# A change to a kernel

A Trainium2 kernel in Tile for eight cores. Each change is traced through the code before it is run; then its result is given, and at the end why.

## The inputs

From the reference program:

~~~python
kernel_name = 'mk_macaron_d1_jaxref_r8_32adeb'
~~~

The reference program's inputs, by name, type and shape, before any split over the cores:

~~~text
L0_attn_x: bfloat16 [16, 256, 128]
L0_attn_Wq: bfloat16 [128, 128]
L0_attn_Wk: bfloat16 [128, 128]
L0_attn_Wv: bfloat16 [128, 128]
L0_attn_Wo: bfloat16 [128, 128]
L0_ffn_Wg: bfloat16 [128, 8]
L0_ffn_W1: bfloat16 [8, 128, 512]
L0_ffn_b1: bfloat16 [8, 512]
L0_ffn_W2: bfloat16 [8, 512, 128]
L0_ffn_b2: bfloat16 [8, 128]
~~~

## The kernel

This version passes the check below.

~~~python
import numpy as np
from concourse import mybir
ALU = mybir.AluOpType
ACTF = mybir.ActivationFunctionType
AX = mybir.AxisListType
F32 = mybir.dt.float32
BF16 = mybir.dt.bfloat16
E, D, F, H, DK, S = 8, 128, 512, 16, 8, 256
SHIFT = 0.25
def input_shard_spec():
    return {"L0_attn_x": (("core_a", "core_b", "hbm"), None, None)}
def _rope_tables():
    pos = np.arange(S, dtype=np.float32)
    rates = np.float32(10000.0) ** (-(2.0 * np.arange(DK // 2, dtype=np.float32)) / DK)
    ang = pos[:, None] * rates[None, :].astype(np.float32)
    pair = (np.arange(D) % DK) // 2
    t = np.stack([np.cos(ang)[:, pair].T, np.sin(ang)[:, pair].T], axis=1)
    return np.ascontiguousarray(t.astype(np.float32))
def kernel(tc, ins, outs):
    nc = tc.nc
    x, out = ins["L0_attn_x"], outs[0]
    rope_d = nc.inline_tensor(_rope_tables(), name="rope_tables")
    km = np.zeros((128, 4), np.float32)
    km[np.arange(128), (np.arange(128) // DK) % 4] = 1.0
    km_d = nc.inline_tensor(km, name="head_rows")
    tie_d = nc.inline_tensor(
        np.broadcast_to(-2e-7 * np.arange(E, dtype=np.float32), (128, 2, E)).copy(), name="tie_order"
    )
    with (
        tc.sbuf_pool(name="const", bufs=1) as cp,
        tc.sbuf_pool(name="work", bufs=2) as wp,
        tc.sbuf_pool(name="hid", bufs=3) as hp,
        tc.psum_pool(name="ps", bufs=2) as pp,
    ):
        xt = [cp.tile([128, 2, D], BF16, name=f"x{s}") for s in range(2)]
        for s in range(2):
            nc.sync.dma_start(out=xt[s][:], in_=x[s].rearrange("(t p) d -> p t d", p=128))
        w1r = cp.tile([128, E, F], BF16, name="w1r")
        w1p = cp.tile([128, E, 4, 128], BF16, name="w1p")
        w2 = cp.tile([128, E, 4, D], BF16, name="w2")
        W1, W2 = ins["L0_ffn_W1"], ins["L0_ffn_W2"]
        wg16 = cp.tile([128, E], BF16, name="wg16")
        nc.scalar.dma_start(out=wg16[:], in_=ins["L0_ffn_Wg"][:, :])
        b1 = cp.tile([1, E * F], BF16, name="b1")
        nc.scalar.dma_start(out=b1[:], in_=ins["L0_ffn_b1"][:, :].flatten().unsqueeze(0))
        for a, b in ((0, 1), (1, 2), (2, 4), (4, 8)):
            nc.sync.dma_start(out=w1r[:, a:b, :], in_=W1[a:b].rearrange("e d f -> d e f"))
        for a, b in ((0, 2), (2, 4), (4, 8)):
            nc.scalar.dma_start(out=w2[:, a:b], in_=W2[a:b].rearrange("e (p c) d -> p e c d", c=4))
        watt = cp.tile([128, 4, 128], BF16, name="watt")
        for i, n in enumerate(("Wq", "Wk", "Wv", "Wo")):
            nc.sync.dma_start(out=watt[:, i, :], in_=ins["L0_attn_" + n][:, :])
        rope = cp.tile([128, 2, S], F32, name="rope")
        nc.sync.dma_start(out=rope[:], in_=rope_d[:, :, :])
        kmask = cp.tile([128, 4], F32, name="kmask")
        nc.sync.dma_start(out=kmask[:], in_=km_d[:, :])
        tie = cp.tile([128, 2, E], F32, name="tie")
        nc.sync.dma_start(out=tie[:], in_=tie_d[:, :, :])
        b2 = cp.tile([E, D], BF16, name="b2")
        nc.sync.dma_start(out=b2[:], in_=ins["L0_ffn_b2"][:, :])
        id32 = cp.tile([128, 128], F32, name="id32")
        idb = cp.tile([128, 128], BF16, name="idb")
        cen = cp.tile([128, 128], BF16, name="cen")
        caus = cp.tile([128, 128], BF16, name="caus")
        brow = cp.tile([1, 128], BF16, name="brow")
        nhalf = cp.tile([128, 2], F32, name="nhalf")
        wg = cp.tile([128, E], F32, name="wg")
        vaug = [cp.tile([128, 2, H, DK + 1], BF16, name=f"vaug{s}") for s in range(2)]
        nc.gpsimd.memset(nhalf[:], -0.5)
        nc.gpsimd.memset(id32[:], 0.0)
        nc.gpsimd.affine_select(out=id32[:], in_=id32[:], compare_op=ALU.not_equal, fill=1.0, base=0,
                                pattern=[[-1, 128]], channel_multiplier=1)
        nc.gpsimd.memset(cen[:], -1.0 / 128)
        nc.gpsimd.affine_select(out=cen[:], in_=cen[:], compare_op=ALU.not_equal, fill=127.0 / 128, base=0,
                                pattern=[[-1, 128]], channel_multiplier=1)
        nc.gpsimd.memset(brow[:], 1.0 / (128 * SHIFT))
        nc.gpsimd.tensor_copy(out=idb[:], in_=id32[:])
        nc.gpsimd.memset(caus[:], 1.0)
        nc.gpsimd.affine_select(out=caus[:], in_=caus[:], compare_op=ALU.is_ge, fill=0.0, base=0,
                                pattern=[[1, 128]], channel_multiplier=-1)
        for s in range(2):
            nc.gpsimd.memset(vaug[s][:], 1.0)
        nc.vector.tensor_copy(out=wg[:], in_=wg16[:])
        def ln_stats(src):
            st = wp.tile([128, 2, 6], F32, tag="st", name="st")
            mv = wp.tile([128, 2, 2], F32, tag="mv", name="mv")
            ve = wp.tile([128, 2], F32, tag="ve", name="ve")
            rs = wp.tile([128, 2], F32, tag="rs", name="rs")
            for t in range(2):
                nc.vector.bn_stats(out=st[:, t, :], in_=src[:, t, :])
            for t in range(2):
                nc.vector.bn_aggr(out=mv[:, t, :], in_=st[:, t, :])
            nc.vector.tensor_scalar(out=ve[:], in0=mv[:, :, 1], scalar1=1e-5, scalar2=None, op0=ALU.add)
            nc.gpsimd.tensor_tensor(out=rs[:], in0=ve[:], in1=nhalf[:], op=ALU.pow)
            return mv, rs
        def normalize(dst, src, mv, rs):
            for t in range(2):
                nc.vector.tensor_scalar(out=dst[:, t, :], in0=src[:, t, :], scalar1=mv[:, t, 0:1],
                                        scalar2=rs[:, t:t + 1], op0=ALU.subtract, op1=ALU.mult)
        def ffn_front(src):
            mv, rs = ln_stats(src)
            xn = wp.tile([128, 2, D], F32, tag="xn32", name="xn32")
            normalize(xn, src, mv, rs)
            tp = pp.tile([128, 2, 128], F32, tag="m", name="tp")
            for t in range(2):
                nc.tensor.transpose(tp[:, t, :], xn[:, t, :], id32[:])
            xT = wp.tile([128, 2, 128], BF16, tag="xT", name="xT")
            nc.scalar.activation(xT[:], tp[:], ACTF.Identity, bias=SHIFT)
            xT32 = wp.tile([128, 2, 128], F32, tag="xT32", name="xT32")
            nc.vector.tensor_copy(out=xT32[:], in_=tp[:])
            lg = pp.tile([128, 2, E], F32, tag="m", name="lg")
            for t in range(2):
                nc.tensor.matmul(lg[:, t, :], lhsT=xT32[:, t, :], rhs=wg[:], start=True, stop=True)
            l = wp.tile([128, 2, E], F32, tag="l", name="l")
            nc.vector.tensor_tensor(out=l[:], in0=lg[:], in1=tie[:], op=ALU.add)
            m8 = wp.tile([128, 2, 8], F32, tag="m8", name="m8")
            for t in range(2):
                nc.vector.max(out=m8[:, t, :], in_=l[:, t, :])
            sg = wp.tile([128, 2, E], F32, tag="sg", name="sg")
            nc.scalar.activation(sg[:], l[:], ACTF.Tanh, scale=0.5)
            nc.vector.tensor_scalar(out=sg[:], in0=sg[:], scalar1=0.25, scalar2=0.25, op0=ALU.mult, op1=ALU.add)
            g = wp.tile([128, 2, E], F32, tag="g", name="g")
            for t in range(2):
                nc.vector.scalar_tensor_tensor(out=g[:, t, :], in0=l[:, t, :], scalar=m8[:, t, 1:2],
                                               in1=sg[:, t, :], op0=ALU.is_ge, op1=ALU.mult)
            gp = pp.tile([E, 2, 128], F32, tag="m", name="gp")
            for t in range(2):
                nc.tensor.transpose(gp[:, t, :], g[:, t, :], id32[:])
            gT = wp.tile([E, 2, 128], BF16, tag="gT", name="gT")
            nc.vector.tensor_copy(out=gT[:], in_=gp[:])
            bp = pp.tile([128, 2, D], F32, tag="m", name="bp")
            for t in range(2):
                nc.tensor.matmul(bp[:, t, :], lhsT=gT[:, t, :], rhs=b2[:], start=True, stop=True)
            acc = wp.tile([128, 2, D], F32, tag="acc", name="acc")
            nc.vector.tensor_tensor(out=acc[:], in0=bp[:], in1=src[:], op=ALU.add)
            return xT, g, acc
        def prep_w1(e):
            ps = pp.tile([128, F], F32, tag="m", name="w1ps")
            nc.tensor.matmul(ps[:], lhsT=cen[:], rhs=w1r[:, e, :], start=True, stop=False)
            nc.tensor.matmul(ps[:], lhsT=brow[:], rhs=b1[:, e * F:(e + 1) * F], start=False, stop=True)
            src = ps[:].rearrange("d (p c) -> d c p", c=4)
            if e % 2 == 0:
                nc.scalar.copy(out=w1p[:, e], in_=src)
            else:
                nc.vector.tensor_copy(out=w1p[:, e], in_=src)
        def ffn_experts(front, dst, prep=False):
            xT, g, acc = front
            for e in range(E):
                if prep:
                    prep_w1(e)
                hps = pp.tile([128, 4, 2 * 128], F32, tag="h", name="hps")
                for c in range(4):
                    nc.tensor.matmul(hps[:, c, :], lhsT=w1p[:, e, c, :], rhs=xT[:], start=True, stop=True)
                h = hp.tile([128, 4, 2, 128], BF16, tag="h", name="h")
                nc.scalar.activation(h[:], hps[:], ACTF.Gelu_apprx_tanh)
                y = pp.tile([128, 2, D], F32, tag="y", name="y")
                for t in range(2):
                    for c in range(4):
                        nc.tensor.matmul(y[:, t, :], lhsT=h[:, c, t, :], rhs=w2[:, e, c, :],
                                         start=(c == 0), stop=(c == 3))
                for t in range(2):
                    o = acc if e < E - 1 else dst
                    nc.vector.scalar_tensor_tensor(out=o[:, t, :], in0=y[:, t, :], scalar=g[:, t, e:e + 1],
                                                   in1=acc[:, t, :], op0=ALU.mult, op1=ALU.add)
        def attn_front(src, s):
            mv, rs = ln_stats(src)
            xn = wp.tile([128, 2, D], BF16, tag="xn16", name="xn16")
            normalize(xn, src, mv, rs)
            tp = pp.tile([128, 2, 128], BF16, tag="m", name="tpb")
            for t in range(2):
                nc.tensor.transpose(tp[:, t, :], xn[:, t, :], idb[:])
            xT = wp.tile([128, 2, 128], BF16, tag="xTa", name="xTa")
            nc.vector.tensor_copy(out=xT[:], in_=tp[:])
            qk = wp.tile([128, 2, S], BF16, tag="qk", name="qk")
            for i in range(2):
                ps = pp.tile([128, 2, S], F32, tag="m", name="qkps")
                nc.tensor.matmul(ps[:, 0, :], lhsT=wT[:, i, :], rhs=xT[:], start=True, stop=True)
                nc.tensor.matmul(ps[:, 1, :], lhsT=wR[:, i, :], rhs=xT[:], start=True, stop=True)
                tmp = wp.tile([128, 2, S], BF16 if False else F32, tag="rt", name="rt")
                nc.vector.tensor_tensor(out=tmp[:], in0=ps[:], in1=rope[:], op=ALU.mult)
                nc.gpsimd.tensor_tensor(out=qk[:, i, :], in0=tmp[:, 0, :], in1=tmp[:, 1, :], op=ALU.add)
            kz = wp.tile([128, 4, S], BF16, tag="kz", name="kz")
            for j in range(4):
                nc.vector.tensor_scalar(out=kz[:, j, :], in0=qk[:, 1, :], scalar1=kmask[:, j:j + 1], scalar2=None,
                                        op0=ALU.mult)
            vp = pp.tile([128, 2, H, DK], F32, tag="m", name="vp")
            for t in range(2):
                nc.tensor.matmul(vp[:, t], lhsT=xT[:, t, :], rhs=wT[:, 2, :], start=True, stop=True)
            nc.vector.tensor_copy(out=vaug[s][:, :, :, 0:DK], in_=vp[:])
            return qk, kz
        def attn_scores(front, s):
            qk, kz = front
            o = pp.tile([128, 2, H, DK + 1], F32, tag="y", name="o")
            for w in range(8):
                j, r0 = w // 2, 2 * (w % 2)
                sp = pp.tile([128, 2, 512], F32, tag="h", name="sp")
                for i in range(2):
                    rows = slice(32 * (r0 + i), 32 * (r0 + i) + 32)
                    nc.tensor.matmul(sp[:, i, 0:256], lhsT=kz[rows, j, 0:128], rhs=qk[rows, 0, 0:256],
                                     start=True, stop=True)
                    nc.tensor.matmul(sp[:, i, 256:384], lhsT=kz[rows, j, 128:256], rhs=qk[rows, 0, 128:256],
                                     start=True, stop=True)
                p = hp.tile([128, 2, 3, 128], BF16, tag="p", name="p")
                nc.scalar.activation(p[:], sp[:, :, 0:384], ACTF.Exp, scale=float(DK) ** -0.5)
                for i in range(2):
                    nc.vector.tensor_tensor(out=p[:, i, 0::2, :], in0=p[:, i, 0::2, :],
                                            in1=caus[:].unsqueeze(1).broadcast_to([128, 2, 128]), op=ALU.mult)
                for i in range(2):
                    h = 4 * (r0 + i) + j
                    nc.tensor.matmul(o[:, 0, h, :], lhsT=p[:, i, 0, :], rhs=vaug[s][:, 0, h, :], start=True, stop=True)
                    nc.tensor.matmul(o[:, 1, h, :], lhsT=p[:, i, 1, :], rhs=vaug[s][:, 0, h, :], start=True, stop=False)
                    nc.tensor.matmul(o[:, 1, h, :], lhsT=p[:, i, 2, :], rhs=vaug[s][:, 1, h, :], start=False, stop=True)
            return o
        def attn_back(o, src):
            rc = wp.tile([128, 2, H], F32, tag="rc", name="rc")
            nc.vector.reciprocal(out=rc[:], in_=o[:, :, :, DK])
            on = wp.tile([128, 2, H, DK], BF16, tag="on", name="on")
            for t in range(2):
                nc.vector.tensor_tensor(out=on[:, t], in0=o[:, t, :, 0:DK],
                                        in1=rc[:, t].unsqueeze(2).broadcast_to([128, H, DK]), op=ALU.mult)
            tp = pp.tile([128, 2, 128], BF16, tag="m", name="otp")
            for t in range(2):
                nc.tensor.transpose(tp[:, t, :], on[:, t].rearrange("p h k -> p (h k)"), idb[:])
            oT = wp.tile([128, 2, 128], BF16, tag="oT", name="oT")
            nc.vector.tensor_copy(out=oT[:], in_=tp[:])
            ps = pp.tile([128, 2, D], F32, tag="m", name="aops")
            for t in range(2):
                nc.tensor.matmul(ps[:, t, :], lhsT=oT[:, t, :], rhs=wT[:, 3, :], start=True, stop=True)
            x2 = wp.tile([128, 2, D], F32, tag="x2", name="x2")
            nc.vector.tensor_tensor(out=x2[:], in0=ps[:], in1=src[:], op=ALU.add)
            return x2
        f1 = [ffn_front(xt[s]) for s in range(2)]
        x1 = [wp.tile([128, 2, D], F32, tag="x1", name=f"x1_{s}") for s in range(2)]
        ffn_experts(f1[0], x1[0], prep=True)
        wT = cp.tile([128, 4, 128], BF16, name="wT")
        wR = cp.tile([128, 2, 128], BF16, name="wR")
        wtp = pp.tile([128, 4, 128], BF16, tag="m", name="wtp")
        for i in range(4):
            nc.tensor.transpose(wtp[:, i, :], watt[:, i, :], idb[:])
        nc.vector.tensor_copy(out=wT[:], in_=wtp[:])
        nc.gpsimd.tensor_scalar(out=wR[:, :, 0::2], in0=wT[:, 0:2, 1::2], scalar1=-1.0, scalar2=None, op0=ALU.mult)
        nc.gpsimd.tensor_copy(out=wR[:, :, 1::2], in_=wT[:, 0:2, 0::2])
        ffn_experts(f1[1], x1[1])
        af = [None, None]
        af[0] = attn_front(x1[0], 0)
        x2 = [None, None]
        o0 = attn_scores(af[0], 0)
        af[1] = attn_front(x1[1], 1)
        x2[0] = attn_back(o0, x1[0])
        o1 = attn_scores(af[1], 1)
        f2 = [None, None]
        f2[0] = ffn_front(x2[0])
        x2[1] = attn_back(o1, x1[1])
        res = cp.tile([128, 2, 2, D], BF16, name="res")
        ffn_experts(f2[0], res[:, 0])
        f2[1] = ffn_front(x2[1])
        ffn_experts(f2[1], res[:, 1])
        every = cp.tile([128, 8, 4 * D], BF16, name="every")
        mine = res[:].rearrange("p s t d -> p (s t d)")
        with tc.collective(replica_groups=[list(range(8))], shared_outs=[every[:]], sems=1) as cc:
            (recv,) = cc.sems
            cc.remote_dma_broadcast_einops(every[:], mine, remote_sem=recv, repeat="R p f -> S p R f")
            cc.wait_inc(recv, 16, acquire=[every[:]])
        nc.sync.dma_start(
            out=out.rearrange("(r s) (t p) d -> p r (s t) d", r=8, p=128),
            in_=every[:].rearrange("p r (q d) -> p r q d", d=D),
        )
~~~

## The check

Each version is built for the chip and then run in the instruction-level simulator with its race detector on. The run must end, and the outputs must be finite and agree with the reference within bounds. A version can fail by a data race, a semaphore race, a deadlock, NaN or inf, wrong values, a read of memory that it has not written, or a refusal by the build. The simulator fills memory that was never written with NaN and refuses most reads of bytes that still belong to an earlier tile. Tile gives a tile its slot at its first write; tiles of one tag take their slots in the order in which the code first writes them, while other ready work may be reordered; a deadlock over slots is found when the kernel is built. The race detector takes semaphore waits and drains, with what follows from them, as order. Queue order serves between TensorE's matmuls and transposes, except in the row-tile case below; on another engine it does not order a compute instruction's write after an earlier compute instruction's read, whatever the distance. It also counts as data races, when nothing orders them, two engines on one PSUM bank and 32-partition quadrant, reads included; two matmuls from different row tiles of one tiling mode into one bank and quadrant; and two Pool instructions in which different Q7 cores both read or both write the same 16 partitions, the cores being counted from each operand's start partition. A wait on an engine's compute instruction covers its earlier compute instructions. Most reads of SBUF or PSUM bytes last written under another tensor's name are refused, padding included.

## Change 1, to the kernel above

~~~diff
--- before.py
+++ after.py
@@ -2,7 +2,6 @@
 from concourse import mybir
 ALU = mybir.AluOpType
 ACTF = mybir.ActivationFunctionType
-AX = mybir.AxisListType
 F32 = mybir.dt.float32
 BF16 = mybir.dt.bfloat16
 E, D, F, H, DK, S = 8, 128, 512, 16, 8, 256
@@ -16,48 +15,70 @@
     pair = (np.arange(D) % DK) // 2
     t = np.stack([np.cos(ang)[:, pair].T, np.sin(ang)[:, pair].T], axis=1)
     return np.ascontiguousarray(t.astype(np.float32))
+class Weave:
+    def __init__(self):
+        self.now, self.tasks = 0, []
+    def add(self, gen, after=0):
+        self.tasks.append([self.now + after, gen])
+    def tick(self):
+        self.now += 1
+        for t in list(self.tasks):
+            while t[0] <= self.now:
+                try:
+                    t[0] = self.now + (next(t[1]) or 0)
+                except StopIteration:
+                    self.tasks.remove(t)
+                    break
+    def run(self, stream):
+        for _ in stream:
+            self.tick()
+    def drain(self):
+        while self.tasks:
+            self.tick()
 def kernel(tc, ins, outs):
     nc = tc.nc
     x, out = ins["L0_attn_x"], outs[0]
     rope_d = nc.inline_tensor(_rope_tables(), name="rope_tables")
     km = np.zeros((128, 4), np.float32)
     km[np.arange(128), (np.arange(128) // DK) % 4] = 1.0
-    km_d = nc.inline_tensor(km, name="head_rows")
-    tie_d = nc.inline_tensor(
-        np.broadcast_to(-2e-7 * np.arange(E, dtype=np.float32), (128, 2, E)).copy(), name="tie_order"
-    )
+    tie = np.broadcast_to(-2e-7 * np.arange(E, dtype=np.float32), (128, E))
+    small_d = nc.inline_tensor(np.concatenate([km, tie], axis=1).astype(np.float32), name="small_tables")
     with (
         tc.sbuf_pool(name="const", bufs=1) as cp,
         tc.sbuf_pool(name="work", bufs=2) as wp,
-        tc.sbuf_pool(name="hid", bufs=3) as hp,
-        tc.psum_pool(name="ps", bufs=2) as pp,
+        tc.sbuf_pool(name="hid", bufs=4) as hp,
+        tc.psum_pool(name="psh", bufs=1) as ph,
+        tc.psum_pool(name="psy", bufs=2) as py,
+        tc.psum_pool(name="psm", bufs=2) as pm,
+        tc.manual_schedule(),
     ):
-        xt = [cp.tile([128, 2, D], BF16, name=f"x{s}") for s in range(2)]
-        for s in range(2):
-            nc.sync.dma_start(out=xt[s][:], in_=x[s].rearrange("(t p) d -> p t d", p=128))
+        xt = cp.tile([128, 4, D], BF16, name="xt")
         w1r = cp.tile([128, E, F], BF16, name="w1r")
+        b1r = cp.tile([1, E * F], BF16, name="b1r")
         w1p = cp.tile([128, E, 4, 128], BF16, name="w1p")
         w2 = cp.tile([128, E, 4, D], BF16, name="w2")
-        W1, W2 = ins["L0_ffn_W1"], ins["L0_ffn_W2"]
         wg16 = cp.tile([128, E], BF16, name="wg16")
+        small = cp.tile([128, 4 + E], F32, name="small")
+        b2 = cp.tile([E, D], BF16, name="b2")
+        watt = cp.tile([128, 4, 128], BF16, name="watt")
+        rope = cp.tile([128, 2, S], F32, name="rope")
+        W1, W2, B1 = ins["L0_ffn_W1"], ins["L0_ffn_W2"], ins["L0_ffn_b1"]
+        def load_w1(q, a, b):
+            q.dma_start(out=w1r[:, a:b, :], in_=W1[a:b].rearrange("e d f -> d e f"))
+        def load_w2(q, a, b):
+            q.dma_start(out=w2[:, a:b], in_=W2[a:b].rearrange("e (p c) d -> p e c d", c=4))
+        xv = x.rearrange("s (t p) d -> p (s t) d", p=128)
+        nc.sync.dma_start(out=xt[:, 0:2], in_=xv[:, 0:2])
         nc.scalar.dma_start(out=wg16[:], in_=ins["L0_ffn_Wg"][:, :])
-        b1 = cp.tile([1, E * F], BF16, name="b1")
-        nc.scalar.dma_start(out=b1[:], in_=ins["L0_ffn_b1"][:, :].flatten().unsqueeze(0))
-        for a, b in ((0, 1), (1, 2), (2, 4), (4, 8)):
-            nc.sync.dma_start(out=w1r[:, a:b, :], in_=W1[a:b].rearrange("e d f -> d e f"))
-        for a, b in ((0, 2), (2, 4), (4, 8)):
-            nc.scalar.dma_start(out=w2[:, a:b], in_=W2[a:b].rearrange("e (p c) d -> p e c d", c=4))
-        watt = cp.tile([128, 4, 128], BF16, name="watt")
-        for i, n in enumerate(("Wq", "Wk", "Wv", "Wo")):
-            nc.sync.dma_start(out=watt[:, i, :], in_=ins["L0_attn_" + n][:, :])
-        rope = cp.tile([128, 2, S], F32, name="rope")
-        nc.sync.dma_start(out=rope[:], in_=rope_d[:, :, :])
-        kmask = cp.tile([128, 4], F32, name="kmask")
-        nc.sync.dma_start(out=kmask[:], in_=km_d[:, :])
-        tie = cp.tile([128, 2, E], F32, name="tie")
-        nc.sync.dma_start(out=tie[:], in_=tie_d[:, :, :])
-        b2 = cp.tile([E, D], BF16, name="b2")
-        nc.sync.dma_start(out=b2[:], in_=ins["L0_ffn_b2"][:, :])
+        nc.gpsimd.dma_start(out=b1r[:], in_=B1[:, :].flatten().unsqueeze(0))
+        load_w1(nc.sync, 0, 1)
+        nc.scalar.dma_start(out=small[:], in_=small_d[:, :])
+        load_w1(nc.sync, 1, 2)
+        load_w2(nc.scalar, 0, 2)
+        load_w1(nc.sync, 2, 4)
+        nc.sync.dma_start(out=xt[:, 2:4], in_=xv[:, 2:4])
+        load_w1(nc.sync, 4, 8)
+        nc.scalar.dma_start(out=b2[:], in_=ins["L0_ffn_b2"][:, :])
         id32 = cp.tile([128, 128], F32, name="id32")
         idb = cp.tile([128, 128], BF16, name="idb")
         cen = cp.tile([128, 128], BF16, name="cen")
@@ -65,6 +86,7 @@
         brow = cp.tile([1, 128], BF16, name="brow")
         nhalf = cp.tile([128, 2], F32, name="nhalf")
         wg = cp.tile([128, E], F32, name="wg")
+        dum = cp.tile([128, 1], F32, name="dum")
         vaug = [cp.tile([128, 2, H, DK + 1], BF16, name=f"vaug{s}") for s in range(2)]
         nc.gpsimd.memset(nhalf[:], -0.5)
         nc.gpsimd.memset(id32[:], 0.0)
@@ -73,127 +95,167 @@
         nc.gpsimd.memset(cen[:], -1.0 / 128)
         nc.gpsimd.affine_select(out=cen[:], in_=cen[:], compare_op=ALU.not_equal, fill=127.0 / 128, base=0,
                                 pattern=[[-1, 128]], channel_multiplier=1)
-        nc.gpsimd.memset(brow[:], 1.0 / (128 * SHIFT))
-        nc.gpsimd.tensor_copy(out=idb[:], in_=id32[:])
-        nc.gpsimd.memset(caus[:], 1.0)
-        nc.gpsimd.affine_select(out=caus[:], in_=caus[:], compare_op=ALU.is_ge, fill=0.0, base=0,
-                                pattern=[[1, 128]], channel_multiplier=-1)
-        for s in range(2):
-            nc.gpsimd.memset(vaug[s][:], 1.0)
-        nc.vector.tensor_copy(out=wg[:], in_=wg16[:])
-        def ln_stats(src):
-            st = wp.tile([128, 2, 6], F32, tag="st", name="st")
-            mv = wp.tile([128, 2, 2], F32, tag="mv", name="mv")
-            ve = wp.tile([128, 2], F32, tag="ve", name="ve")
-            rs = wp.tile([128, 2], F32, tag="rs", name="rs")
-            for t in range(2):
+        nc.vector.memset(brow[:], 1.0 / (128 * SHIFT))
+        nc.vector.memset(dum[:], 0.0)
+        nc.scalar.activation(dum[:], dum[:], ACTF.Gelu_apprx_tanh)
+        def late_constants():
+            nc.gpsimd.tensor_copy(out=idb[:], in_=id32[:])
+            nc.gpsimd.memset(caus[:], 1.0)
+            nc.gpsimd.affine_select(out=caus[:], in_=caus[:], compare_op=ALU.is_ge, fill=0.0, base=0,
+                                    pattern=[[1, 128]], channel_multiplier=-1)
+            for s in range(2):
+                nc.gpsimd.memset(vaug[s][:], 1.0)
+        def ln_stats(src, n):
+            st = wp.tile([128, n, 6], F32, tag="st", name="st")
+            mv = wp.tile([128, n, 2], F32, tag=f"mv{n}", name="mv", bufs=3)
+            ve = wp.tile([128, n], F32, tag=f"ve{n}", name="ve")
+            rs = wp.tile([128, n], F32, tag=f"rs{n}", name="rs", bufs=3)
+            for t in range(n):
                 nc.vector.bn_stats(out=st[:, t, :], in_=src[:, t, :])
-            for t in range(2):
+            for t in range(n):
                 nc.vector.bn_aggr(out=mv[:, t, :], in_=st[:, t, :])
             nc.vector.tensor_scalar(out=ve[:], in0=mv[:, :, 1], scalar1=1e-5, scalar2=None, op0=ALU.add)
-            nc.gpsimd.tensor_tensor(out=rs[:], in0=ve[:], in1=nhalf[:], op=ALU.pow)
+            nc.gpsimd.tensor_tensor(out=rs[:], in0=ve[:], in1=nhalf[:, 0:n], op=ALU.pow)
             return mv, rs
-        def normalize(dst, src, mv, rs):
-            for t in range(2):
+        def normalize(dst, src, mv, rs, n):
+            for t in range(n):
                 nc.vector.tensor_scalar(out=dst[:, t, :], in0=src[:, t, :], scalar1=mv[:, t, 0:1],
                                         scalar2=rs[:, t:t + 1], op0=ALU.subtract, op1=ALU.mult)
-        def ffn_front(src):
-            mv, rs = ln_stats(src)
-            xn = wp.tile([128, 2, D], F32, tag="xn32", name="xn32")
-            normalize(xn, src, mv, rs)
-            tp = pp.tile([128, 2, 128], F32, tag="m", name="tp")
-            for t in range(2):
-                nc.tensor.transpose(tp[:, t, :], xn[:, t, :], id32[:])
-            xT = wp.tile([128, 2, 128], BF16, tag="xT", name="xT")
+        def ffn_front(src, f, evac=None):
+            f["src"] = src[:, 0, :]
+            f["acc"] = wp.tile([128, D], F32, tag="acc", name="acc", bufs=3)
+            mv, rs = ln_stats(src, 1)
+            yield 2
+            xn = wp.tile([128, 1, D], F32, tag="xn32", name="xn32")
+            normalize(xn, src, mv, rs, 1)
+            yield 1
+            tp = pm.tile([128, 128], F32, tag="m", name="tp")
+            nc.tensor.transpose(tp[:], xn[:, 0, :], id32[:])
+            yield 1
+            xT = f["xT"] = wp.tile([128, 128], BF16, tag="xT", name="xT", bufs=3)
             nc.scalar.activation(xT[:], tp[:], ACTF.Identity, bias=SHIFT)
-            xT32 = wp.tile([128, 2, 128], F32, tag="xT32", name="xT32")
+            xT32 = wp.tile([128, 128], F32, tag="xT32", name="xT32")
             nc.vector.tensor_copy(out=xT32[:], in_=tp[:])
-            lg = pp.tile([128, 2, E], F32, tag="m", name="lg")
-            for t in range(2):
-                nc.tensor.matmul(lg[:, t, :], lhsT=xT32[:, t, :], rhs=wg[:], start=True, stop=True)
-            l = wp.tile([128, 2, E], F32, tag="l", name="l")
-            nc.vector.tensor_tensor(out=l[:], in0=lg[:], in1=tie[:], op=ALU.add)
-            m8 = wp.tile([128, 2, 8], F32, tag="m8", name="m8")
-            for t in range(2):
-                nc.vector.max(out=m8[:, t, :], in_=l[:, t, :])
-            sg = wp.tile([128, 2, E], F32, tag="sg", name="sg")
+            yield 1
+            lg = pm.tile([128, E], F32, tag="m", name="lg")
+            nc.tensor.matmul(lg[:], lhsT=xT32[:], rhs=wg[:], start=True, stop=True)
+            yield 1
+            l = wp.tile([128, E], F32, tag="l", name="l")
+            nc.vector.tensor_tensor(out=l[:], in0=lg[:], in1=small[:, 4:4 + E], op=ALU.add)
+            m8 = wp.tile([128, 8], F32, tag="m8", name="m8")
+            nc.vector.max(out=m8[:], in_=l[:])
+            sg = wp.tile([128, E], F32, tag="sg", name="sg")
             nc.scalar.activation(sg[:], l[:], ACTF.Tanh, scale=0.5)
             nc.vector.tensor_scalar(out=sg[:], in0=sg[:], scalar1=0.25, scalar2=0.25, op0=ALU.mult, op1=ALU.add)
-            g = wp.tile([128, 2, E], F32, tag="g", name="g")
-            for t in range(2):
-                nc.vector.scalar_tensor_tensor(out=g[:, t, :], in0=l[:, t, :], scalar=m8[:, t, 1:2],
-                                               in1=sg[:, t, :], op0=ALU.is_ge, op1=ALU.mult)
-            gp = pp.tile([E, 2, 128], F32, tag="m", name="gp")
-            for t in range(2):
-                nc.tensor.transpose(gp[:, t, :], g[:, t, :], id32[:])
-            gT = wp.tile([E, 2, 128], BF16, tag="gT", name="gT")
+            g = f["g"] = wp.tile([128, E], F32, tag="g", name="g", bufs=3)
+            nc.vector.scalar_tensor_tensor(out=g[:], in0=l[:], scalar=m8[:, 1:2],
+                                           in1=sg[:], op0=ALU.is_ge, op1=ALU.mult)
+            yield 1
+            gp = pm.tile([E, 128], F32, tag="m", name="gp")
+            nc.tensor.transpose(gp[:], g[:], id32[:])
+            yield 1
+            gT = wp.tile([E, 128], BF16, tag="gT", name="gT")
             nc.vector.tensor_copy(out=gT[:], in_=gp[:])
-            bp = pp.tile([128, 2, D], F32, tag="m", name="bp")
-            for t in range(2):
-                nc.tensor.matmul(bp[:, t, :], lhsT=gT[:, t, :], rhs=b2[:], start=True, stop=True)
-            acc = wp.tile([128, 2, D], F32, tag="acc", name="acc")
-            nc.vector.tensor_tensor(out=acc[:], in0=bp[:], in1=src[:], op=ALU.add)
-            return xT, g, acc
+            yield 1
+            bp = pm.tile([128, D], F32, tag="m", name="bp")
+            nc.tensor.matmul(bp[:], lhsT=gT[:], rhs=b2[:], start=True, stop=True)
+            yield 1
+            acc = f["acc"]
+            nc.vector.tensor_tensor(out=acc[:], in0=bp[:], in1=acc[:], op=ALU.add)
+            f["done"] = True
         def prep_w1(e):
-            ps = pp.tile([128, F], F32, tag="m", name="w1ps")
+            ps = pm.tile([128, F], F32, tag="m", name="w1ps")
             nc.tensor.matmul(ps[:], lhsT=cen[:], rhs=w1r[:, e, :], start=True, stop=False)
-            nc.tensor.matmul(ps[:], lhsT=brow[:], rhs=b1[:, e * F:(e + 1) * F], start=False, stop=True)
+            nc.tensor.matmul(ps[:], lhsT=brow[:], rhs=b1r[:, e * F:(e + 1) * F], start=False, stop=True)
             src = ps[:].rearrange("d (p c) -> d c p", c=4)
-            if e % 2 == 0:
+            if e % 2:
                 nc.scalar.copy(out=w1p[:, e], in_=src)
             else:
                 nc.vector.tensor_copy(out=w1p[:, e], in_=src)
-        def ffn_experts(front, dst, prep=False):
-            xT, g, acc = front
-            for e in range(E):
-                if prep:
-                    prep_w1(e)
-                hps = pp.tile([128, 4, 2 * 128], F32, tag="h", name="hps")
+        nh = [0]
+        def ffn_stream(tiles, look=2, prep=False):
+            units = [(i, e) for i in range(len(tiles)) for e in range(E)]
+            pend = []
+            def finish():
+                i, e, h = pend.pop(0)
+                f, dst = tiles[i]
+                y = py.tile([128, D], F32, tag="y", name="y")
                 for c in range(4):
-                    nc.tensor.matmul(hps[:, c, :], lhsT=w1p[:, e, c, :], rhs=xT[:], start=True, stop=True)
-                h = hp.tile([128, 4, 2, 128], BF16, tag="h", name="h")
+                    nc.tensor.matmul(y[:], lhsT=h[:, c, :], rhs=w2[:, e, c, :], start=(c == 0), stop=(c == 3))
+                o = f["acc"][:] if e < E - 1 else dst
+                nc.vector.scalar_tensor_tensor(out=o, in0=y[:], scalar=f["g"][:, e:e + 1],
+                                               in1=f["acc"][:] if e else f["src"], op0=ALU.mult, op1=ALU.add)
+            for i, e in units:
+                if prep and i == 0 and e + 2 < E:
+                    prep_w1(e + 2)
+                hps = ph.tile([128, 4, 128], F32, tag=f"h{nh[0]}", offset=2048 * (nh[0] % 4), name="hps")
+                nh[0] += 1
+                for c in range(4):
+                    nc.tensor.matmul(hps[:, c, :], lhsT=w1p[:, e, c, :], rhs=tiles[i][0]["xT"][:], start=True, stop=True)
+                h = hp.tile([128, 4, 128], BF16, tag="h", name="h")
                 nc.scalar.activation(h[:], hps[:], ACTF.Gelu_apprx_tanh)
-                y = pp.tile([128, 2, D], F32, tag="y", name="y")
-                for t in range(2):
-                    for c in range(4):
-                        nc.tensor.matmul(y[:, t, :], lhsT=h[:, c, t, :], rhs=w2[:, e, c, :],
-                                         start=(c == 0), stop=(c == 3))
-                for t in range(2):
-                    o = acc if e < E - 1 else dst
-                    nc.vector.scalar_tensor_tensor(out=o[:, t, :], in0=y[:, t, :], scalar=g[:, t, e:e + 1],
-                                                   in1=acc[:, t, :], op0=ALU.mult, op1=ALU.add)
-        def attn_front(src, s):
-            mv, rs = ln_stats(src)
+                pend.append((i, e, h))
+                if len(pend) > look:
+                    finish()
+                yield
+            while pend:
+                finish()
+                yield
+        def attn_front(src, s, f):
+            mv, rs = ln_stats(src, 2)
+            yield 2
             xn = wp.tile([128, 2, D], BF16, tag="xn16", name="xn16")
-            normalize(xn, src, mv, rs)
-            tp = pp.tile([128, 2, 128], BF16, tag="m", name="tpb")
+            normalize(xn, src, mv, rs, 2)
+            yield 1
+            tp = pm.tile([128, 2, 128], BF16, tag="m", name="tpb")
             for t in range(2):
                 nc.tensor.transpose(tp[:, t, :], xn[:, t, :], idb[:])
+            yield 1
             xT = wp.tile([128, 2, 128], BF16, tag="xTa", name="xTa")
             nc.vector.tensor_copy(out=xT[:], in_=tp[:])
-            qk = wp.tile([128, 2, S], BF16, tag="qk", name="qk")
-            for i in range(2):
-                ps = pp.tile([128, 2, S], F32, tag="m", name="qkps")
+            yield 1
+            qk = f["qk"] = wp.tile([128, 2, S], BF16, tag="qk", name="qk")
+            kz = f["kz"] = wp.tile([128, 4, S], BF16, tag="kz", name="kz")
+            for i in (1, 0):
+                ps = pm.tile([128, 2, S], F32, tag="m", name="qkps")
                 nc.tensor.matmul(ps[:, 0, :], lhsT=wT[:, i, :], rhs=xT[:], start=True, stop=True)
                 nc.tensor.matmul(ps[:, 1, :], lhsT=wR[:, i, :], rhs=xT[:], start=True, stop=True)
-                tmp = wp.tile([128, 2, S], BF16 if False else F32, tag="rt", name="rt")
+                yield 1
+                tmp = wp.tile([128, 2, S], F32, tag="rt", name="rt")
                 nc.vector.tensor_tensor(out=tmp[:], in0=ps[:], in1=rope[:], op=ALU.mult)
-                nc.gpsimd.tensor_tensor(out=qk[:, i, :], in0=tmp[:, 0, :], in1=tmp[:, 1, :], op=ALU.add)
-            kz = wp.tile([128, 4, S], BF16, tag="kz", name="kz")
-            for j in range(4):
-                nc.vector.tensor_scalar(out=kz[:, j, :], in0=qk[:, 1, :], scalar1=kmask[:, j:j + 1], scalar2=None,
-                                        op0=ALU.mult)
-            vp = pp.tile([128, 2, H, DK], F32, tag="m", name="vp")
+                if i == 1:
+                    nc.vector.tensor_tensor(out=qk[:, i, :], in0=tmp[:, 0, :], in1=tmp[:, 1, :], op=ALU.add)
+                    for j in range(4):
+                        eng = nc.gpsimd if j % 2 else nc.vector
+                        eng.tensor_scalar(out=kz[:, j, :], in0=qk[:, 1, :], scalar1=small[:, j:j + 1], scalar2=None,
+                                          op0=ALU.mult)
+                else:
+                    nc.vector.tensor_tensor(out=qk[:, i, :], in0=tmp[:, 0, :], in1=tmp[:, 1, :], op=ALU.add)
+                yield 1
+            vp = pm.tile([128, 2, H, DK], F32, tag="m", name="vp")
             for t in range(2):
                 nc.tensor.matmul(vp[:, t], lhsT=xT[:, t, :], rhs=wT[:, 2, :], start=True, stop=True)
+            yield 1
             nc.vector.tensor_copy(out=vaug[s][:, :, :, 0:DK], in_=vp[:])
-            return qk, kz
-        def attn_scores(front, s):
-            qk, kz = front
-            o = pp.tile([128, 2, H, DK + 1], F32, tag="y", name="o")
-            for w in range(8):
+        nw = [0]
+        def attn_scores(fronts):
+            waves = [(s, f, w) for s, f in fronts for w in range(8)]
+            pend = []
+            def finish():
+                s, f, j, r0, p = pend.pop(0)
+                o = f["o"]
+                for i in range(2):
+                    h = 4 * (r0 + i) + j
+                    nc.tensor.matmul(o[:, 0, h, :], lhsT=p[:, i, 0, :], rhs=vaug[s][:, 0, h, :], start=True, stop=True)
+                    nc.tensor.matmul(o[:, 1, h, :], lhsT=p[:, i, 1, :], rhs=vaug[s][:, 0, h, :], start=True, stop=False)
+                    nc.tensor.matmul(o[:, 1, h, :], lhsT=p[:, i, 2, :], rhs=vaug[s][:, 1, h, :], start=False, stop=True)
+            for s, f, w in waves:
+                if w == 0:
+                    f["o"] = py.tile([128, 2, H, DK + 1], F32, tag="y", name="o")
+                qk, kz = f["qk"], f["kz"]
                 j, r0 = w // 2, 2 * (w % 2)
-                sp = pp.tile([128, 2, 512], F32, tag="h", name="sp")
+                sp = ph.tile([128, 2, 512], F32, tag=f"w{nw[0]}", offset=4096 * (nw[0] % 2), name="sp")
+                nw[0] += 1
                 for i in range(2):
                     rows = slice(32 * (r0 + i), 32 * (r0 + i) + 32)
                     nc.tensor.matmul(sp[:, i, 0:256], lhsT=kz[rows, j, 0:128], rhs=qk[rows, 0, 0:256],
@@ -202,61 +264,98 @@
                                      start=True, stop=True)
                 p = hp.tile([128, 2, 3, 128], BF16, tag="p", name="p")
                 nc.scalar.activation(p[:], sp[:, :, 0:384], ACTF.Exp, scale=float(DK) ** -0.5)
-                for i in range(2):
-                    nc.vector.tensor_tensor(out=p[:, i, 0::2, :], in0=p[:, i, 0::2, :],
-                                            in1=caus[:].unsqueeze(1).broadcast_to([128, 2, 128]), op=ALU.mult)
-                for i in range(2):
-                    h = 4 * (r0 + i) + j
-                    nc.tensor.matmul(o[:, 0, h, :], lhsT=p[:, i, 0, :], rhs=vaug[s][:, 0, h, :], start=True, stop=True)
-                    nc.tensor.matmul(o[:, 1, h, :], lhsT=p[:, i, 1, :], rhs=vaug[s][:, 0, h, :], start=True, stop=False)
-                    nc.tensor.matmul(o[:, 1, h, :], lhsT=p[:, i, 2, :], rhs=vaug[s][:, 1, h, :], start=False, stop=True)
-            return o
-        def attn_back(o, src):
+                nc.vector.tensor_tensor(out=p[:, :, 0::2, :], in0=p[:, :, 0::2, :],
+                                        in1=caus[:].unsqueeze(1).unsqueeze(1).broadcast_to([128, 2, 2, 128]),
+                                        op=ALU.mult)
+                pend.append((s, f, j, r0, p))
+                if len(pend) > 1:
+                    finish()
+                yield
+            while pend:
+                finish()
+                yield
+        def attn_back(f, src, x2):
+            o = f["o"]
             rc = wp.tile([128, 2, H], F32, tag="rc", name="rc")
             nc.vector.reciprocal(out=rc[:], in_=o[:, :, :, DK])
             on = wp.tile([128, 2, H, DK], BF16, tag="on", name="on")
             for t in range(2):
                 nc.vector.tensor_tensor(out=on[:, t], in0=o[:, t, :, 0:DK],
                                         in1=rc[:, t].unsqueeze(2).broadcast_to([128, H, DK]), op=ALU.mult)
-            tp = pp.tile([128, 2, 128], BF16, tag="m", name="otp")
+            yield 1
+            tp = pm.tile([128, 2, 128], BF16, tag="m", name="otp")
             for t in range(2):
                 nc.tensor.transpose(tp[:, t, :], on[:, t].rearrange("p h k -> p (h k)"), idb[:])
+            yield 1
             oT = wp.tile([128, 2, 128], BF16, tag="oT", name="oT")
             nc.vector.tensor_copy(out=oT[:], in_=tp[:])
-            ps = pp.tile([128, 2, D], F32, tag="m", name="aops")
+            yield 1
+            ps = pm.tile([128, 2, D], F32, tag="m", name="aops")
             for t in range(2):
                 nc.tensor.matmul(ps[:, t, :], lhsT=oT[:, t, :], rhs=wT[:, 3, :], start=True, stop=True)
-            x2 = wp.tile([128, 2, D], F32, tag="x2", name="x2")
+            yield 1
             nc.vector.tensor_tensor(out=x2[:], in0=ps[:], in1=src[:], op=ALU.add)
-            return x2
-        f1 = [ffn_front(xt[s]) for s in range(2)]
-        x1 = [wp.tile([128, 2, D], F32, tag="x1", name=f"x1_{s}") for s in range(2)]
-        ffn_experts(f1[0], x1[0], prep=True)
         wT = cp.tile([128, 4, 128], BF16, name="wT")
         wR = cp.tile([128, 2, 128], BF16, name="wR")
-        wtp = pp.tile([128, 4, 128], BF16, tag="m", name="wtp")
-        for i in range(4):
-            nc.tensor.transpose(wtp[:, i, :], watt[:, i, :], idb[:])
-        nc.vector.tensor_copy(out=wT[:], in_=wtp[:])
-        nc.gpsimd.tensor_scalar(out=wR[:, :, 0::2], in0=wT[:, 0:2, 1::2], scalar1=-1.0, scalar2=None, op0=ALU.mult)
-        nc.gpsimd.tensor_copy(out=wR[:, :, 1::2], in_=wT[:, 0:2, 0::2])
-        ffn_experts(f1[1], x1[1])
-        af = [None, None]
-        af[0] = attn_front(x1[0], 0)
-        x2 = [None, None]
-        o0 = attn_scores(af[0], 0)
-        af[1] = attn_front(x1[1], 1)
-        x2[0] = attn_back(o0, x1[0])
-        o1 = attn_scores(af[1], 1)
-        f2 = [None, None]
-        f2[0] = ffn_front(x2[0])
-        x2[1] = attn_back(o1, x1[1])
-        res = cp.tile([128, 2, 2, D], BF16, name="res")
-        ffn_experts(f2[0], res[:, 0])
-        f2[1] = ffn_front(x2[1])
-        ffn_experts(f2[1], res[:, 1])
+        def weights_task():
+            wtp = pm.tile([128, 4, 128], BF16, tag="m", name="wtp")
+            for i in range(4):
+                nc.tensor.transpose(wtp[:, i, :], watt[:, i, :], idb[:])
+            yield 1
+            nc.vector.tensor_copy(out=wT[:], in_=wtp[:])
+            nc.gpsimd.tensor_scalar(out=wR[:, :, 0::2], in0=wT[:, 0:2, 1::2], scalar1=-1.0, scalar2=None, op0=ALU.mult)
+            nc.gpsimd.tensor_copy(out=wR[:, :, 1::2], in_=wT[:, 0:2, 0::2])
+        wv = Weave()
+        nc.vector.tensor_copy(out=wg[:], in_=wg16[:])
+        f1 = [{} for _ in range(4)]
+        x1 = [cp.tile([128, 2, D], F32, name=f"x1_{s}") for s in range(2)]
+        x2 = [cp.tile([128, 2, D], F32, name=f"x2_{s}") for s in range(2)]
+        res = cp.tile([128, 4, D], BF16, name="res")
+        def first():
+            g0 = ffn_front(xt[:, 0:1, :], f1[0])
+            next(g0); next(g0)
+            prep_w1(0)
+            next(g0); next(g0)
+            prep_w1(1)
+            load_w2(nc.scalar, 2, 4)
+            return g0
+        g0 = first()
+        late_constants()
+        load_w2(nc.gpsimd, 4, 8)
+        for i, n in enumerate(("Wq", "Wk", "Wv", "Wo")):
+            nc.sync.dma_start(out=watt[:, i, :], in_=ins["L0_attn_" + n][:, :])
+        nc.sync.dma_start(out=rope[:], in_=rope_d[:, :, :])
+        wv.add(g0, 1)
+        wv.add(ffn_front(xt[:, 1:2, :], f1[1]), 1)
+        wv.add(ffn_front(xt[:, 2:3, :], f1[2]), 9)
+        wv.add(ffn_front(xt[:, 3:4, :], f1[3]), 13)
+        wv.add(weights_task(), 11)
+        af = [{}, {}]
+        wv.add(attn_front(x1[0], 0, af[0]), 19)
+        wv.run(ffn_stream([(f1[t], x1[t // 2][:, t % 2, :]) for t in range(4)], prep=True))
+        f2 = [{} for _ in range(4)]
+        wv.add(attn_front(x1[1], 1, af[1]), 0)
+        def seq_back(s, waits):
+            yield from attn_back(af[s], x1[s], x2[s])
+            yield 1
+            wv.add(ffn_front(x2[s][:, 0:1, :], f2[2 * s]), waits[0])
+            wv.add(ffn_front(x2[s][:, 1:2, :], f2[2 * s + 1]), waits[1])
+        def scores():
+            st = attn_scores([(0, af[0]), (1, af[1])])
+            n = 0
+            for _ in st:
+                n += 1
+                if n == 9:
+                    wv.add(seq_back(0, (0, 1)), 1)
+                yield
+        wv.run(scores())
+        wv.add(seq_back(1, (1, 3)), 0)
+        while "g" not in f2[0]:
+            wv.tick()
+        wv.run(ffn_stream([(f2[t], res[:, t, :]) for t in range(4)]))
+        wv.drain()
         every = cp.tile([128, 8, 4 * D], BF16, name="every")
-        mine = res[:].rearrange("p s t d -> p (s t d)")
+        mine = res[:].rearrange("p q d -> p (q d)")
         with tc.collective(replica_groups=[list(range(8))], shared_outs=[every[:]], sems=1) as cc:
             (recv,) = cc.sems
             cc.remote_dma_broadcast_einops(every[:], mine, remote_sem=recv, repeat="R p f -> S p R f")
~~~

### Trace

1. The diff, in order.
- `Weave`: a tick scheduler. `add` sets a due tick, and `tick` advances `now` and resumes due generators.
- Tables: head mask and tie order merge into `small` [128, 12].
- Pools: `hid` goes to 4 buffers. PSUM splits into `ph` (explicit offsets), `py` (2) and `pm` (2), and `tc.manual_schedule()` is added.
- Loads: `xt` becomes one [128, 4, D] tile, and loads are reordered over sync, scalar and gpsimd.
- Constants: `brow` and `dum` move to vector, and the rest move to `late_constants`.
- `ln_stats`/`normalize` take n, with tags `mv1`, `rs1` at 3 buffers.
- `ffn_front` becomes a generator per 128-row tile. `acc` (3 buffers) is created at its start and added to at its end.
- `ffn_stream`: expert 0 reads `f["src"]`, and `finish` lags by two units.
- Attention becomes generators, with `sp` at fixed offsets.
- Driver: fronts added with delays 1, 1, 9, 13, and so on.

2. PSUM space. `hps` is 4*128*4 = 2048 bytes at offsets 0, 2048, 4096, 6144. `sp` is 4096 bytes at 0 or 4096. That is four banks, plus two for `py` and two for `pm`: eight in all. `o` takes 2*16*9*4 = 1152 bytes, inside one bank. The space fits. How the pool treats overlapping offsets under different tags is left out of the printed code.

3. Early reads. `wg` is copied from `wg16` before `first()`. `first()` resumes g0 four times (stats, normalize, transpose, `xT`/`xT32`) and calls `prep_w1(0)` and `prep_w1(1)`. These use `cen`, `brow`, `b1r` and `id32`, all written above. `idb` is written in `late_constants()` before `weights_task` runs. Each name has its writer earlier in the code.

4. `w1p` order. Unit (0, e) calls `prep_w1(e + 2)` for e = 0..5, so experts 2..7 are prepared at units 0..5, each ahead of its use at unit e + 2. Closed.

5. The `m` slots in the busy part. At tick 4, g0 reads `gp` and then front 1 writes `tp`. Unit 4 writes and reads `w1ps` beside it. At tick 5, g0 writes `bp` while front 1 reads `tp`. At these ticks no point has three live tiles, so two slots do there.

6. Does each `acc` get written before it is read? The first writer in `ffn_stream` is expert 0: `in1=f["acc"][:] if e else f["src"]`, which writes `f["acc"]` without reading it. The front ends with `nc.vector.tensor_tensor(out=acc[:], in0=bp[:], in1=acc[:], op=ALU.add)`, which reads `acc`. At the front's start there is only the `tile()` call, which writes nothing. The add must therefore come after the `finish` of expert 0 of the same tile.

7. Counting. Unit n (n = 8*i + e) is issued before tick n + 1. With `look=2`, `finish` of unit n runs inside unit n + 2. So `acc` of tile i is first written in unit 8*i + 2, before tick 8*i + 3.
A front added with delay d resumes at d (stats, `yield 2`), d+2 (normalize), d+3 (`tp`), d+4 (`xT`), d+5 (`lg`), d+6 (`g`), d+7 (`gp`), d+8 (`gT`), d+9 (`bp`), d+10 (the add).

8. Tile 0. g0 is due at tick 1 with `lg` next: `lg` 1, `g` 2, `gp` 3, `gT` 4, `bp` 5, add 6. Expert 0 finishes in unit 2, after `g` at tick 2. The add follows, and expert 7 finishes in unit 9. This order holds.

9. Tile 1, d = 1: the add is at tick 11. The first write is in unit 10, just before that tick. Unit 8 needs `xT`, written at tick 5. It holds with no margin.

10. Tile 2, d = 9: the add is at tick 19, and the first write is in unit 18. It holds, again with no margin.

11. Tile 3, d = 13: `xT` at 17, `g` at 19, `bp` at 22, add at 23. The first write of its `acc` by expert 0 is `finish` of unit 24, in unit 26, before tick 27. The add is issued three units earlier. Is there another writer of this `acc`? `f["acc"] = wp.tile(...)` is the only creation, and no memset or copy touches it. `f["done"] = True` is set but nothing waits on it. The add thus reads a tile that nothing has written.

12. What the bytes are. `acc` has `bufs=3`, and tiles are first written in the order 0, 1, 2, 3. The add itself is tile 3's first write, so it takes tile 0's slot, whose last access is expert 7 in unit 9. Its input `acc` then covers bytes last written under tile 0's `acc`. Such a read is refused. Can the scheduler move the add past unit 26? In program order the add writes `acc`, and the later expert 0 overwrites it. That write-after-write pair stays in order, so nothing turns it round.

13. Second half. Once `"g" in f2[0]` at tick T, the stream gives `gp` T+1, `gT` T+2, `bp` T+3, add T+4. Expert 0 finishes in unit 2, before T+3, so tile 0 holds. `f2[1]` is added with a delay one greater, so its add comes near T+5, while its expert 0 finishes in unit 10. The same fault recurs there.

14. Were the read let through, tile 3's expert 0 would overwrite `acc` with `y*g + src`, losing the `b2` term: wrong values, but later than the read.

15. Attention front 0 starts at tick 19. `x1[0]` is completed by unit 15's `finish` in unit 17, so that read is covered. The new mask multiply writes and reads `p` in place on vector, and its access pattern has partition plus three free dims.

16. Weighing. The read of tile 3's `acc` in front 3 is fixed by the code's own tick counts and occurs on every schedule. It comes before the `f2[1]` recurrence and before any value comparison. The builder's handling of PSUM offsets is the remaining unknown. The forecast is a refused read of bytes not written under that tile's name.

Verdict before the run: it reads memory that it has not written, or goes out of bounds (chance of passing: 4 in 100).

### Result

The version read memory that it had not written, or went out of bounds.

~~~text
concourse.bass_interp.WorkerFailure: Worker process crashed during simulation: 1 (exit code 1), 2 (exit code 1), 3 (exit code 1), 4 (exit code 1), 5 (exit code 1), 6 (exit code 1), 7 (exit code 1), 8 (exit code 1)
Worker 1 raised RuntimeError: Attempt to read data for sbuf tensor acc_461 (id: 80) accessed memory that's potentially conflicting with
- acc_165 (line 126, id: 33)
(The other workers' errors are in this exception's `raised`, and on stderr.)
~~~

## Trying a fix

Steps 11 and 12 found it: likely `acc_461` is tile 3's and `acc_165` tile 0's, three `acc` tiles earlier. Whichever writer comes first must start from `src`. Elsewhere, wave 8 reads `qk[:, 0]` before tick 43 writes it, and wave 9 reads `vaug[1]` before tick 45.

~~~diff
--- before.py
+++ after.py
@@ -162,5 +162,5 @@
             yield 1
             acc = f["acc"]
-            nc.vector.tensor_tensor(out=acc[:], in0=bp[:], in1=acc[:], op=ALU.add)
+            nc.vector.tensor_tensor(out=acc[:], in0=bp[:], in1=acc[:] if "begun" in f else f["src"], op=ALU.add)
             f["done"] = True
         def prep_w1(e):
@@ -185,5 +185,7 @@
                 o = f["acc"][:] if e < E - 1 else dst
                 nc.vector.scalar_tensor_tensor(out=o, in0=y[:], scalar=f["g"][:, e:e + 1],
-                                               in1=f["acc"][:] if e else f["src"], op0=ALU.mult, op1=ALU.add)
+                                               in1=f["acc"][:] if e or "done" in f else f["src"],
+                                               op0=ALU.mult, op1=ALU.add)
+                f["begun"] = True
             for i, e in units:
                 if prep and i == 0 and e + 2 < E:
@@ -349,4 +351,6 @@
                     wv.add(seq_back(0, (0, 1)), 1)
                 yield
+        for _ in range(2):
+            wv.tick()
         wv.run(scores())
         wv.add(seq_back(1, (1, 3)), 0)
~~~

The two flags follow code order, so the first writer takes `src` and the second adds to `acc`, for `f2[1]` to `f2[3]` too. Three buffers still serve: `f2[3]` first writes after `f2[0]`'s expert 7. Two ticks put wave 8 before tick 45 and wave 9 before tick 46, behind both writes. No instruction or space is added. The remaining risk is a race or slot wait that the refused read hid. Chance of passing: 84 in 100.

The patched version passed the check.

The run confirms that both halves together pass the check; it was not run on a chip. It does not test the two idle ticks alone, so the early reads of `qk` and `vaug[1]` rest on the tick count. The flags cure the `acc` order and keep every stream. The ticks give up starting scores beside front 1's statistics. Copying `src` into `acc` at each front's start, with expert 0 then adding to `acc` instead of `f["src"]` and with a fourth buffer, should also mend the `acc` order; it was not run.

## Why change 1 failed

A read-modify-write is sound only if code order puts a write of the same tile before it. Otherwise it reads what the slot happens to hold: the check refuses bytes last written under another tile's name and fills memory never written with NaN. Before the change, `bp` plus `src` was the first write of `acc`, ahead of any expert.

By the count, two plain reads also came before the write that they need. Nothing had written sequence 1's `qk[:, 0]` when wave 8 read it. `vaug[1]` had its memset to 1.0, so its early read would likely show only as wrong values. The earlier code finished `attn_front(x1[1], 1)` before `attn_scores(af[1], 1)`.

A chip would be harmed: not run, but by the code expert 0 then overwrites `acc`, so the `b2` term is lost wherever `b2` is nonzero.

The trace in hindsight. The forecast was right, by the true cause. Steps 11 and 12 decided it.

Step 13 is false in one number: "its add comes near T+5". `seq_back(0, (0, 1))` adds both fronts inside one tick, whose loop runs over a copy of the task list, so both start at the next tick and the add is at T+4. It still precedes unit 10. The same fault also hits `f2[2]` (T+13 against unit 18) and `f2[3]` (T+15 against unit 26), which the step omitted. The patched version has none of these, nor step 14's lost `b2`.

Step 2 left the offset handling open; the build got through to simulation, so it was not refused there. Step 1 is false on the constants: `nhalf`, `id32` and `cen` stay on gpsimd ahead of `late_constants`, and `dum` is new, not moved.

Step 16 calls the PSUM offsets the remaining unknown, but the trace never counted attention front 1. That front starts at the first tick of `wv.run(scores())` and writes `qk[:, 0, :]` at the ninth, while the first wave of sequence 1 reads it after the eighth. The message does not report this read; the patched version's two ticks put the write first.

To carry over. When straight-line code becomes interleaved generators and a buffer's initialising write moves to another stream, count for every tile, not just the first, whether that write is issued before each read of the buffer, a read-modify-write included.
